# Soft mixture-of-experts phase: a crossbar DMA transpose added to the sync queue's start-up sequence

A Trainium2 kernel in raw Bass, reviewed for correctness before it was run.

## The reference

~~~python
import numpy as np
import jax
import jax.numpy as jnp
def _softmax(x, axis=-1):
    return jax.nn.softmax(x, axis=axis)
def _gelu(x):
    return jax.nn.gelu(x, approximate=True)
def _silu(x):
    return jax.nn.silu(x)
def _sigmoid(x):
    return jax.nn.sigmoid(x)
def _layernorm(x, axis=-1, eps=1e-05):
    m = jnp.mean(x, axis=axis, keepdims=True)
    v = jnp.var(x, axis=axis, keepdims=True)
    return (x - m) / jnp.sqrt(v + eps)
def _scatter_add(tgt, idx, src, axis=0):
    return tgt.at[idx].add(src)
def _segment_sum(src, seg, n):
    return jax.ops.segment_sum(src, seg, n)
kernel_name = 'mk_flamingo_gated_d2_seqx_r4_e1defa'
def setup_inputs(seed: int=0):
    np.random.seed(seed)
    _w = jnp.asarray
    def _rec_inputs():
        import jax
        import jax.numpy as jnp
        _rk = jax.random.key(seed)
        x = 0.0003765 + 1 * jax.random.normal(jax.random.fold_in(_rk, 1), (8, 256, 512), jnp.float32)
        _lenS = 256 - jax.random.randint(jax.random.fold_in(_rk, 7), (8,), 0, max(1, 256 // 4) + 1, jnp.int32)
        _lenS2 = 256 - jax.random.randint(jax.random.fold_in(_rk, 8), (8,), 0, max(1, 256 // 4) + 1, jnp.int32)
        _ctx_2048P = jax.random.normal(jax.random.fold_in(_rk, 11), (8, 16, 512), jnp.float32)
        _ctx_2048c = jax.random.dirichlet(jax.random.fold_in(_rk, 511), 0.3 * jnp.ones((16,), jnp.float32), (8, 256))
        _ctx_2048t = jnp.einsum('bsk,bkd->bsd', _ctx_2048c, _ctx_2048P)
        _ctx_2048t = _ctx_2048t * jax.lax.rsqrt(jnp.mean(jnp.square(_ctx_2048t)) + 1e-12) * 0.953939
        ctx_2048 = -0.000292821 + 1.00034 * (_ctx_2048t + 0.3 * jax.random.normal(jax.random.fold_in(_rk, 611), (8, 256, 512), jnp.float32))
        _g = jax.random.normal(jax.random.fold_in(_rk, 9001), (2, 2), jnp.float32)
        _g = jnp.sign(_g) * jnp.maximum(jnp.abs(_g), 1.0) + (_g == 0) * 1.0
        g_xattn = _g[0]
        g_ffn = _g[1]
        return (x, ctx_2048, g_xattn, g_ffn)
    x, ctx_2048, g_xattn, g_ffn = _rec_inputs()
    def _L0_xattn_setup():
        import jax, jax.numpy as jnp
        import numpy as np
        key = jax.random.key(seed)
        k1, k2, k3, k4, k5 = jax.random.split(key, 5)
        B, D_MODEL, L = (2, 256, 512)
        HEAD_DIM = 8
        H = D_MODEL // HEAD_DIM
        return {'k': jax.random.normal(k1, (B, D_MODEL, L), dtype=jnp.float32), 'v': jax.random.normal(k2, (B, D_MODEL, L), dtype=jnp.float32), 'q': jax.random.normal(k3, (B, D_MODEL, L), dtype=jnp.float32), 'ssm_kernel': jax.random.normal(k4, (H, L), dtype=jnp.float32), 'D': jax.random.normal(k5, (H,), dtype=jnp.float32), 'head_dim': HEAD_DIM}
    _L0_xattn_all = _L0_xattn_setup()
    _L0_xattn_in = {k: v for k, v in _L0_xattn_all.items() if k in ('ssm_kernel', 'D')}
    del _L0_xattn_all
    def _L0_ffn_setup():
        import jax, jax.numpy as jnp
        import numpy as np
        B, S, H, I, E, TOP_K, NS = (2, 512, 512, 352, 8, 2, 2)
        SI = I * NS
        INIT = 0.02
        key = jax.random.key(seed)
        ks = jax.random.split(key, 9)
        f32 = jnp.float32
        return {'hidden_states': jax.random.normal(ks[0], (B, S, H), f32), 'router_w': jax.random.normal(ks[1], (E, H), f32) * INIT, 'gate_w': jax.random.normal(ks[2], (E, H, I), f32) * INIT, 'up_w': jax.random.normal(ks[3], (E, H, I), f32) * INIT, 'down_w': jax.random.normal(ks[4], (E, I, H), f32) * INIT, 's_gate_w': jax.random.normal(ks[5], (H, SI), f32) * INIT, 's_gate_b': jnp.zeros((SI,), f32), 's_up_w': jax.random.normal(ks[6], (H, SI), f32) * INIT, 's_up_b': jnp.zeros((SI,), f32), 's_down_w': jax.random.normal(ks[7], (SI, H), f32) * INIT, 's_down_b': jnp.zeros((H,), f32)}
    _L0_ffn_all = _L0_ffn_setup()
    _L0_ffn_in = {k: v for k, v in _L0_ffn_all.items() if k in ('router_w', 'gate_w', 'up_w', 'down_w', 's_gate_w', 's_gate_b', 's_up_w', 's_up_b', 's_down_w', 's_down_b')}
    del _L0_ffn_all
    def _L1_xattn_setup():
        import jax, jax.numpy as jnp
        import numpy as np
        EPS = 1e-06
        NUM_HEADS = 16
        def _feature_map(x):
            return jnp.where(x > 0, x + 1.0, jnp.exp(x))
        key = jax.random.key(seed)
        ks = jax.random.split(key, 7)
        B, L, S, D = (4, 1024, 1024, 512)
        sc = 1.0 / np.sqrt(D)
        return {'query': jax.random.normal(ks[0], (B, L, D), jnp.float32), 'kv': jax.random.normal(ks[1], (B, S, D), jnp.float32), 'Wq': jax.random.normal(ks[2], (D, D), jnp.float32) * sc, 'Wg': jax.random.normal(ks[3], (D, D), jnp.float32) * sc, 'bg': jnp.ones((D,), jnp.float32), 'Wkv': jax.random.normal(ks[4], (2 * D, D), jnp.float32) * sc, 'Wo': jax.random.normal(ks[5], (D, D), jnp.float32) * sc}
    _L1_xattn_all = _L1_xattn_setup()
    _L1_xattn_in = {k: v for k, v in _L1_xattn_all.items() if k in ('Wq', 'Wg', 'bg', 'Wkv', 'Wo')}
    del _L1_xattn_all
    def _L1_ffn_setup():
        import jax, jax.numpy as jnp
        import numpy as np
        LN_EPS = 1e-05
        L2_EPS = 1e-12
        def _l2norm(v, axis):
            n = jnp.sqrt(jnp.sum(v * v, axis=axis, keepdims=True))
            return v / jnp.maximum(n, L2_EPS)
        key = jax.random.key(seed)
        ks = jax.random.split(key, 4)
        B, N, D, E, S, H = (8, 512, 512, 16, 128, 128)
        x = jax.random.normal(ks[0], (B, N, D), dtype=jnp.float32)
        mu = jax.random.normal(ks[1], (D, E, S), dtype=jnp.float32) / np.sqrt(D)
        W1 = jax.random.normal(ks[2], (E, D, H), dtype=jnp.float32) * np.sqrt(2.0 / D)
        W2 = jax.random.normal(ks[3], (E, H, D), dtype=jnp.float32) * np.sqrt(2.0 / (H + D))
        return {'x': x, 'gamma': jnp.ones((D,), jnp.float32), 'beta': jnp.zeros((D,), jnp.float32), 'mu': mu, 'scale': jnp.ones((1,), jnp.float32), 'W1': W1, 'b1': jnp.zeros((E, H), jnp.float32), 'W2': W2, 'b2': jnp.zeros((E, D), jnp.float32)}
    _L1_ffn_all = _L1_ffn_setup()
    _L1_ffn_in = {k: v for k, v in _L1_ffn_all.items() if k in ('gamma', 'beta', 'mu', 'scale', 'W1', 'b1', 'W2', 'b2')}
    del _L1_ffn_all
    return {'x': x, 'ctx_2048': ctx_2048, 'g_xattn': g_xattn, 'g_ffn': g_ffn, 'L0_xattn_ssm_kernel': _L0_xattn_in['ssm_kernel'], 'L0_xattn_D': _L0_xattn_in['D'], 'L0_ffn_router_w': _L0_ffn_in['router_w'], 'L0_ffn_gate_w': _L0_ffn_in['gate_w'], 'L0_ffn_up_w': _L0_ffn_in['up_w'], 'L0_ffn_down_w': _L0_ffn_in['down_w'], 'L0_ffn_s_gate_w': _L0_ffn_in['s_gate_w'], 'L0_ffn_s_gate_b': _L0_ffn_in['s_gate_b'], 'L0_ffn_s_up_w': _L0_ffn_in['s_up_w'], 'L0_ffn_s_up_b': _L0_ffn_in['s_up_b'], 'L0_ffn_s_down_w': _L0_ffn_in['s_down_w'], 'L0_ffn_s_down_b': _L0_ffn_in['s_down_b'], 'L1_xattn_Wq': _L1_xattn_in['Wq'], 'L1_xattn_Wg': _L1_xattn_in['Wg'], 'L1_xattn_bg': _L1_xattn_in['bg'], 'L1_xattn_Wkv': _L1_xattn_in['Wkv'], 'L1_xattn_Wo': _L1_xattn_in['Wo'], 'L1_ffn_gamma': _L1_ffn_in['gamma'], 'L1_ffn_beta': _L1_ffn_in['beta'], 'L1_ffn_mu': _L1_ffn_in['mu'], 'L1_ffn_scale': _L1_ffn_in['scale'], 'L1_ffn_W1': _L1_ffn_in['W1'], 'L1_ffn_b1': _L1_ffn_in['b1'], 'L1_ffn_W2': _L1_ffn_in['W2'], 'L1_ffn_b2': _L1_ffn_in['b2']}
def reference(x, ctx_2048, g_xattn, g_ffn, L0_xattn_ssm_kernel, L0_xattn_D, L0_ffn_router_w, L0_ffn_gate_w, L0_ffn_up_w, L0_ffn_down_w, L0_ffn_s_gate_w, L0_ffn_s_gate_b, L0_ffn_s_up_w, L0_ffn_s_up_b, L0_ffn_s_down_w, L0_ffn_s_down_b, L1_xattn_Wq, L1_xattn_Wg, L1_xattn_bg, L1_xattn_Wkv, L1_xattn_Wo, L1_ffn_gamma, L1_ffn_beta, L1_ffn_mu, L1_ffn_scale, L1_ffn_W1, L1_ffn_b1, L1_ffn_W2, L1_ffn_b2):
    import jax
    import jax.numpy as jnp
    def _L0_xattn_ref(k, v, q, ssm_kernel, D, head_dim):
        import jax, jax.numpy as jnp
        import numpy as np
        B, HD, L = k.shape
        H = HD // head_dim
        fft_size = 2 * L
        k_ = k.reshape(B, H, head_dim, L)
        v_ = v.reshape(B, H, head_dim, L)
        q_ = q.reshape(B, H, head_dim, L)
        kv = jnp.einsum('bhil,bhjl->bijhl', k_, v_)
        kv_f = jnp.fft.rfft(kv, n=fft_size)
        kernel_f = jnp.fft.rfft(ssm_kernel, n=fft_size)
        y = jnp.fft.irfft(kv_f * kernel_f, n=fft_size)[..., :L]
        out = y + kv * D[None, None, None, :, None]
        out = jnp.einsum('bijhl,bhil->bjhl', out, q_)
        out = jnp.transpose(out, (0, 2, 1, 3)).reshape(B, H * head_dim, L)
        return out.astype(k.dtype)
    def _L0_ffn_ref(hidden_states, router_w, gate_w, up_w, down_w, s_gate_w, s_gate_b, s_up_w, s_up_b, s_down_w, s_down_b):
        import jax, jax.numpy as jnp
        import numpy as np
        B, S, H, I, E, TOP_K, NS = (2, 512, 512, 352, 8, 2, 2)
        SI = I * NS
        INIT = 0.02
        b, s, h = hidden_states.shape
        x = hidden_states.reshape(-1, h)
        T = x.shape[0]
        num_experts = router_w.shape[0]
        logits = x @ router_w.T
        probs = jax.nn.softmax(logits.astype(jnp.float32), axis=-1)
        topk_w, topk_idx = jax.lax.top_k(probs, TOP_K)
        topk_w = topk_w / jnp.sum(topk_w, axis=-1, keepdims=True)
        combine = jnp.zeros((T, num_experts), probs.dtype)
        combine = combine.at[jnp.arange(T)[:, None], topk_idx].add(topk_w)
        def expert_step(acc, ws):
            gw, uw, dw, ce = ws
            out = jax.nn.silu(x @ gw) * (x @ uw) @ dw
            return (acc + ce[:, None].astype(out.dtype) * out, None)
        moe_out, _ = jax.lax.scan(expert_step, jnp.zeros_like(x), (gate_w, up_w, down_w, combine.T))
        shared = jax.nn.silu(x @ s_gate_w + s_gate_b) * (x @ s_up_w + s_up_b) @ s_down_w + s_down_b
        return (moe_out + shared).reshape(b, s, h)
    def _L1_xattn_ref(query, kv, Wq, Wg, bg, Wkv, Wo):
        import jax, jax.numpy as jnp
        import numpy as np
        EPS = 1e-06
        NUM_HEADS = 16
        def _feature_map(x):
            return jnp.where(x > 0, x + 1.0, jnp.exp(x))
        B, L, D = query.shape
        S = kv.shape[1]
        H = NUM_HEADS
        hd = D // H
        q = query @ Wq.T
        gate = jax.nn.sigmoid(query @ Wg.T + bg)
        kvp = kv @ Wkv.T
        k, v = jnp.split(kvp, 2, axis=-1)
        q = _feature_map(q.reshape(B, L, H, hd).transpose(0, 2, 1, 3))
        k = _feature_map(k.reshape(B, S, H, hd).transpose(0, 2, 1, 3))
        v = v.reshape(B, S, H, hd).transpose(0, 2, 1, 3)
        kv_summary = jnp.einsum('bhsd,bhse->bhde', k, v)
        k_sum = k.sum(axis=-2)
        z = 1.0 / (jnp.einsum('bhld,bhd->bhl', q, k_sum)[..., None] + EPS)
        attn = jnp.einsum('bhld,bhde->bhle', q, kv_summary) * z
        attn = attn.transpose(0, 2, 1, 3).reshape(B, L, D)
        out = attn * gate @ Wo.T
        return out
    def _L1_ffn_ref(x, gamma, beta, mu, scale, W1, b1, W2, b2):
        import jax, jax.numpy as jnp
        import numpy as np
        LN_EPS = 1e-05
        L2_EPS = 1e-12
        def _l2norm(v, axis):
            n = jnp.sqrt(jnp.sum(v * v, axis=axis, keepdims=True))
            return v / jnp.maximum(n, L2_EPS)
        B, N, D = x.shape
        _, E, S = mu.shape
        mean = jnp.mean(x, axis=-1, keepdims=True)
        var = jnp.mean(jnp.square(x - mean), axis=-1, keepdims=True)
        x_ln = (x - mean) / jnp.sqrt(var + LN_EPS) * gamma + beta
        x_n = _l2norm(x_ln, -1) * scale
        mu_n = _l2norm(mu, 0)
        logits = jnp.einsum('bnd,des->bnes', x_n, mu_n)
        dispatch = jax.nn.softmax(logits, axis=1)
        combine = jax.nn.softmax(logits.reshape(B, N, E * S), axis=-1)
        slot_in = jnp.einsum('bnd,bnes->besd', x_ln, dispatch)
        h = jax.nn.gelu(jnp.einsum('besd,edh->besh', slot_in, W1) + b1[None, :, None, :], approximate=False)
        slot_out = jnp.einsum('besh,ehd->besd', h, W2) + b2[None, :, None, :]
        out = jnp.einsum('bsd,bns->bnd', slot_out.reshape(B, E * S, D), combine)
        return out
    x = x + jnp.tanh(g_xattn[0]) * _L0_xattn_ref(ctx_2048, ctx_2048, _layernorm(x, axis=-1), L0_xattn_ssm_kernel, L0_xattn_D, 8)
    x = x + jnp.tanh(g_ffn[0]) * _L0_ffn_ref(_layernorm(x, axis=-1), L0_ffn_router_w, L0_ffn_gate_w, L0_ffn_up_w, L0_ffn_down_w, L0_ffn_s_gate_w, L0_ffn_s_gate_b, L0_ffn_s_up_w, L0_ffn_s_up_b, L0_ffn_s_down_w, L0_ffn_s_down_b)
    x = x + jnp.tanh(g_xattn[1]) * _L1_xattn_ref(_layernorm(x, axis=-1), ctx_2048, L1_xattn_Wq, L1_xattn_Wg, L1_xattn_bg, L1_xattn_Wkv, L1_xattn_Wo)
    x = x + jnp.tanh(g_ffn[1]) * _L1_ffn_ref(_layernorm(x, axis=-1), L1_ffn_gamma, L1_ffn_beta, L1_ffn_mu, L1_ffn_scale, L1_ffn_W1, L1_ffn_b1, L1_ffn_W2, L1_ffn_b2)
    return x
_drawn_inputs = setup_inputs
def setup_inputs(seed=0):
    import zlib
    import numpy as np
    out = dict(_drawn_inputs(seed))
    spreads = {'g_ffn': (-1.0, 0.6),
     'L0_ffn_s_gate_b': (0.0, 0.8),
     'L0_ffn_s_up_b': (0.0, 0.8),
     'L0_ffn_s_down_b': (0.0, 2.0),
     'L1_xattn_bg': (1.0, 0.6),
     'L1_ffn_gamma': (1.0, 0.6),
     'L1_ffn_beta': (0.0, 0.8),
     'L1_ffn_b1': (0.0, 2.0),
     'L1_ffn_b2': (0.0, 2.0)}
    factors = {'L0_ffn_router_w': 8.0,
     'L0_ffn_gate_w': 8.0,
     'L0_ffn_up_w': 8.0,
     'L0_ffn_down_w': 8.0,
     'L0_ffn_s_gate_w': 8.0,
     'L0_ffn_s_up_w': 8.0,
     'L0_ffn_s_down_w': 8.0,
     'L1_xattn_Wq': 8.0,
     'L1_xattn_Wg': 8.0,
     'L1_xattn_Wkv': 6.678,
     'L1_xattn_Wo': 6.82,
     'L1_ffn_mu': 64.0,
     'L1_ffn_W1': 8.0,
     'L1_ffn_W2': 8.0}
    for name, (base, spread) in spreads.items():
        noise = np.random.default_rng([zlib.crc32(name.encode()), seed]).standard_normal(out[name].shape)
        drawn = base * np.exp(spread * noise) if base else spread * noise
        out[name] = jnp.asarray(drawn.astype(out[name].dtype))
    for name, factor in factors.items():
        out[name] = (out[name] * factor).astype(out[name].dtype)
    return out
~~~

## The kernel before

This version passed the check below.

Parts that the change does not touch are left out, as marked.

~~~python
from contextlib import ExitStack, contextmanager
import numpy as np
import concourse.bass as bass
from concourse import mybir
F32, F16, I32 = mybir.dt.float32, mybir.dt.float16, mybir.dt.int32
ACT = mybir.ActivationFunctionType
ALU = mybir.AluOpType
AX = mybir.AxisListType
P = 128
B, N, D = 8, 256, 512
T = B * N
TT = T // P
KD = D // P
CH = 4 * P
NCH = T // CH
SSM_H, SSM_I = 32, 8
PAIRS = SSM_I * (SSM_I + 1) // 2
GH = 16
GROUPS = SSM_H // GH
LN_EPS = 1e-5
@contextmanager
def phase(nc):
    with nc.cleanup_on_exit(), ExitStack() as stack:
        yield stack
def opener(nc, stack):
    def sb(name, shape, dt=F32):
        return stack.enter_context(nc.sbuf_tensor(name, shape, dt))
    def ps(name, shape, dt=F32):
        return stack.enter_context(nc.psum_tensor(name, shape, dt))
    def sem(name):
        return nc.alloc_semaphore(name)
# ... lines 32 to 37 left out
class LayerNorm:
# ... lines 39 to 47 left out
    def statistics(self, nc, dve, rows, c):
        for t in range(self.tiles):
            self.tile(nc, rows, t)
# ... lines 51 to 78 left out
STEPS = SSM_H // 2
GSTEPS = STEPS // 2
PAIRED = 2 * B * PAIRS
SLOTS_T = 9
RUN = 8 * SLOTS_T
WRAP = SSM_I + 4
# ... lines 85 to 90 left out
def conv_stage(nc, k, x, ctx, ssm_reversed, ssm_d, g_xattn, g_ffn, ssm_split, x1):
    PAD = D + P
    with phase(nc) as st:
# ... lines 94 to 99 left out
        T_BUFS, M_BUFS, RING = 2, 3, 3
# ... lines 101 to 248 left out
        def _(dve):
# ... lines 250 to 305 left out
            def normalise(n):
# ... lines 307 to 309 left out
                for t in range(4):
                    ln.tile(nc, half, t)
# ... lines 312 to 391 left out
E, I_MOE = 8, 352
I_SH = 704
MK = -(-I_MOE // P)
SK = -(-I_SH // P)
TILES = (2 * T + E * (P - 1)) // P
SLOTS = TILES * P
def rows_of(width, m):
    return min(P, width - m * P)
def shared_phase(nc, k, w, x1, xn_out, x1s, router_t, gate, up, s_gate, s_gate_b, s_up, s_up_b, s_down, s_down_b):
    with phase(nc) as st:
# ... lines 402 to 441 left out
        NP = len(pieces)
# ... lines 443 to 624 left out
def route_phase(nc, k, w, down):
    C = 2 * TT
    with phase(nc) as st:
# ... lines 628 to 649 left out
        DOWN_BUFS, BY_POOL = 4, 6
# ... lines 651 to 712 left out
        def _(dve):
# ... lines 714 to 719 left out
            V = nc.vector
# ... lines 721 to 775 left out
def expert_phase(nc, k, w, xn, y_out):
    U = 3
    assert TILES % U == 0
    MT = MK - 1
    TAIL = I_MOE - MT * P
    with phase(nc) as st:
# ... lines 782 to 796 left out
        BODY = 2 * U
        PEEL = 9
        LOOPS = (TILES - PEEL) // BODY
# ... lines 800 to 920 left out
QUAD = P // HD1
XATTN_EPS = 1e-6
RING = 8
KV_SCALE = 1.0 / N
def xattn_phase(nc, k, x1s, y_rows, ctx, wq_t, wg_t, bg_cols, wkv_t, wo_t, x3):
    with phase(nc) as st:
        sb, ps, sem = opener(nc, st)
        X_BUFS = 3
# ... lines 929 to 937 left out
        ct = tuple(sb(f"a_ct_{q}", [P, KD, CH], F16) for q in ("hi", "lo"))
        xt = tuple(sb(f"a_xt_{q}", [P, KD, CH], F16) for q in ("hi", "lo"))
        low, low_exp = sb("a_low", [P, 2, D]), sb("a_low_exp", [P, 2, D])
        feat = sb("a_feat", [P, 2, D])
# ... lines 942 to 969 left out
        NP = len(pieces)
# ... lines 971 to 986 left out
        READ = {"TC": (c_lo, 4), "TX": (x_lo, 4), "K": (feat_done, 8), "Q": (feat_done, 8), "V": (v_lo_done, 4), "G": (gate_exp, 4),
                "SM": (kv_done, 4), "AT": (weighted_done, 8), "OUT": (out_read, 4)}
        SECOND = {"KF": "K", "QF": "Q"}
# ... lines 990 to 1064 left out
        def _(act):
            A = nc.scalar.activation
            def step(c, op, n, bank):
# ... lines 1068 to 1072 left out
                if op == "TX":
                    act.wait_ge(x_turned, c * 4 + n + 1)
                    if c:
                        act.wait_ge(g_done, c * 4)
                    A(xt[0][:, :, n * P:(n + 1) * P], ring[:, bank, :].rearrange("p (k i) -> p k i", i=P), ACT.Copy).then_inc(x_hi, 1)
                if op == "WS":
                    act.wait_ge(w_loaded[n % 2], (n // 2 + 1) * 16)
# ... lines 1080 to 1120 left out
        def _(dve):
            V = nc.vector
# ... lines 1123 to 1131 left out
            def step(c, op, n, bank):
                if op == "CB":
# ... lines 1134 to 1143 left out
                    ln.tile(nc, x2[:, u], n)
# ... lines 1145 to 1155 left out
                if op in ("TC", "TX"):
                    hi_done, lo_done, dst = (c_hi, c_lo, ct) if op == "TC" else (x_hi, x_lo, xt)
                    tok = slice(n * P, (n + 1) * P)
                    dve.wait_ge(hi_done, c * 4 + n + 1)
# ... lines 1160 to 1217 left out
        def _(pe):
# ... lines 1219 to 1227 left out
            def step(c, op, n, bank):
# ... lines 1229 to 1245 left out
                    last.then_inc(v_done if o else k_done, 1)
                if op in ("Q", "G"):
                    wt, made = (wq, q_done) if op == "Q" else (wg, g_done)
                    pe.wait_ge(x_lo, c * 4 + 4)
                    pe.wait_ge(w_lo, 4 if op == "Q" else 6)
                    for b in range(KD):
                        last = three(ring[:, bank, :], [a[:, b, n * P:(n + 1) * P] for a in wt], [a[:, b, :] for a in xt], b == 0, b == KD - 1)
                    last.then_inc(made, 1)
                if op == "SM":
                    b, half = divmod(n, 2)
                    pe.wait_ge(feat_lo, c * 8 + 4)
                    pe.wait_ge(v_lo_done, c * 4 + 4)
                    pe.wait_ge(mask_made, 1)
                    for q in range(2):
                        m = half * 2 + q
                        full, half_ = slice(q * N, (q + 1) * N), slice(q * N, q * N + P)
                        for t in (2 * b, 2 * b + 1):
                            kh, kl = (a[:, t, m * P:(m + 1) * P] for a in (k_hi, k_lo))
                            mm(ring[:, bank, full], kh, v_hi[:, t, m, :], start=(t == 2 * b), stop=False)
                            mm(ring[:, bank, half_], kh, v_lo[:, t, m, :], start=False, stop=False)
                            last = mm(ring[:, bank, full], kl, v_hi[:, t, m, :], start=False, stop=(t == 2 * b + 1))
                    last.then_inc(sum_done, 1)
                if op == "AT":
                    b, m = divmod(n, KD)
                    pe.wait_ge(feat_lo, c * 8 + 8)
                    pe.wait_ge(kv_lo_done, c * 2 + b + 1)
                    qs = [a[:, m, b * N:(b + 1) * N] for a in (q_hi, q_lo)]
                    for o in range(2):
                        last = three(ring[:, bank, o * N:(o + 1) * N], [a[:, b, m, o, :] for a in (kv_hi, kv_lo)], qs, True, True)
                    last.then_inc(mix_done, 1)
                if op == "OUT":
                    pe.wait_ge(a_lo_done, c * 8 + (n // 2 + 1) * 4)
                    pe.wait_ge(w_lo, NP)
                    for m in range(KD):
                        last = three(ring[:, bank, :], [a[:, m, n * P:(n + 1) * P] for a in (a_hi, a_lo)],
                                     [a[:, m, :] for a in wo], m == 0, m == KD - 1)
                    last.then_inc(out_done, 1)
            run(step)
EXPERTS2, SLOTS2, HID2 = 16, 128, 128
ES = EXPERTS2 * SLOTS2
NJ = ES // D
JE = D // SLOTS2
L2_EPS = 1e-12
BIAS_ROWS = 64 + EXPERTS2
def soft_moe_phase(nc, k, w, x3, gamma, beta, mu, scale, w1, b1, w2, b2, out):
    with phase(nc) as st:
        sb, ps, sem = opener(nc, st)
        ln1, ln2 = LayerNorm(sb, sem, "s1", 2), LayerNorm(sb, sem, "s2", 2)
        gam, bet = sb("s_gamma", [P, D]), sb("s_beta", [P, D])
        scl, b1_rows = sb("s_scale", [P, 1]), sb("s_b1", [P, ES])
        b2s = sb("s_b2", [EXPERTS2, D])
        b2q, part_q = sb("s_b2q", [BIAS_ROWS, D], F16), sb("s_part_q", [BIAS_ROWS, 2, P], F16)
        x_ln, x_res = sb("s_xln", [P, 2, D]), sb("s_res", [P, 2, D])
        waste = sb("s_waste", [P, 2, D], F16)
        squares, l2, rs = sb("s_squares", [P, 2]), sb("s_l2", [P, 2]), sb("s_rs", [P, 2])
        xt = tuple(sb(f"s_xt_{q}", [P, KD, N], F16) for q in ("hi", "lo"))
        lg = sb("s_lg", [P, 2, ES])
        top, low = sb("s_top", [P, 2, NJ]), sb("s_low", [P, 2])
        slot_top, slot_low = sb("s_slot_top", [P, 4, 2]), sb("s_slot_low", [P, 4, 2])
        slot_sum, slot_inv = sb("s_slot_sum", [P, EXPERTS2]), sb("s_slot_inv", [P, EXPERTS2])
        dt = sb("s_dt", [P, 2, 2, N])
        ed = tuple(sb(f"s_ed_{q}", [P, 2, ES], F16) for q in ("hi", "lo"))
        et = tuple(sb(f"s_et_{q}", [P, EXPERTS2, N], F16) for q in ("hi", "lo"))
        part = sb("s_part", [P, 2, EXPERTS2])
        rn = sb("s_rn", [P, 2])
        xw = tuple(sb(f"s_xw_{q}", [P, 2, ES], F16) for q in ("hi", "lo"))
        h32 = sb("s_h32", [P, D])
        hp = tuple(sb(f"s_h_{q}", [P, 2, D], F16) for q in ("hi", "lo"))
        G_BUFS = 3
        g = tuple(sb(f"s_g_{q}", [P, G_BUFS, D], F16) for q in ("hi", "lo"))
        ones = sb("s_ones", [P, 1])
        mu_inv = sb("s_mu_inv", [P, NJ, JE])
        mu_in = [e[:, :, :].rearrange("p a b -> p (a b)").bitcast(F32).rearrange("p (k d) -> p k d", k=KD) for e in (*et, *ed)]
        mu_square = [a[:, 0:2, :].rearrange("p u d -> p (u d)").bitcast(F32) for a in (*hp, *g)]
        PIECES, BUFS = EXPERTS2, 4
        PAIRS2 = EXPERTS2 // 2
        piece_in = [a[:, 8 * i:8 * i + 8, :].rearrange("p e i -> p (e i)").bitcast(F32) for a in et for i in range(2)]
        ring = ps("s_ring", [P, 6, D])
        acc = ps("s_acc", [P, 2, D])
        names = ("small", "b1_loaded", "b2_loaded", "ones_made", "b2_hi", "b2_lo", "mu_squared", "mu_summed", "mu_rooted", "mu_floored", "mu_inverted", "mu_spread", "mu_scaled", "mu_hi", "mu_lo",
                 "piece_hi", "piece_lo", "x_loaded", "res_loaded", "x1_done", "x_affine", "x_gamma", "xln_done", "squared",
                 "l2_done", "l2_floored", "l2_inverted", "rs_done", "turned", "xt_hi", "xt_lo",
                 "logits", "lg_out", "top_done", "top_all", "low_done", "d_turned", "slot_top_done", "slot_low_done", "dt_exp",
                 "slot_inverted", "u_turned", "ed_hi", "ed_lo", "e_done", "part_done",
                 "zn_done", "zn_inv", "rn_done", "part_turned", "part_hi", "part_lo", "et_turned", "et_hi", "et_lo",
                 "z_done", "xw_hi", "xw_lo", "h_done", "h_scaled", "h_act", "h_hi", "h_lo", "g_done", "g_hi", "g_lo",
                 "c_done", "out_done", "stored")
        S = {n: sem(f"s_{n}") for n in names}
        mu_loaded = [sem(f"s_mu_loaded{j}") for j in range(NJ)]
        piece_loaded = [sem(f"s_piece_loaded{u}") for u in range(BUFS)]
        block = st.enter_context(nc.Block())
        x_d, out_d = (a.rearrange("(c p) d -> p c d", p=P) for a in (x3, out))
        def ops(op, first, end, nxt=0):
            return [(nxt, op, n) for n in range(first, end)]
        TURNS = ES * 2 // (4 * P)
        def softmax_in(n):
            return ((ops("U", n - 3, n - 2, 1) if n >= 3 else []) + (ops("F", n - 1, n, 1) if 1 <= n <= TURNS else [])
                    + (ops("W", n - 2, n - 1, 1) if 2 <= n <= TURNS + 1 else []) + (ops("D", n, n + 1, 1) if n < TURNS else []))
        def normalise(nxt):
            return [(nxt, op, 0) for op in ("N1a", "N1b", "N2a", "N2b", "N3a", "N3b")]
        def late(op, n):
            return ops(op, n, n + 1, 1)
        def H(n):
            return ops("H", n, n + 1)
        def gelu(n):
            return ops("HG", n, n + 1)
        def split_h(n):
            return ops("HH", n, n + 1)
        def G(n):
            return ops("G", n, n + 1)
        def C(n):
            return ops("C", 2 * n, 2 * n + 2)
        def one(op, n, nxt=1):
            return ops(op, n, n + 1, nxt)
        def normalised(nxt):
            return [[o] for o in normalise(nxt)]
        N1a, N1b, N2a, N2b, N3a, N3b = normalised(2)
        body = (ops("X", 0, 2, 1) + H(0) + ops("B", 0, 1) + gelu(0) + late("L", 0) + split_h(0) + H(1) + gelu(1) + late("L", 1) + split_h(1)
                + G(0) + G(1) + late("L", 2) + H(2) + gelu(2) + N1a + C(0) + G(2) + N1b + late("L", 3) + N2a + split_h(2) + C(1) + G(3) + N2b
                + H(3) + gelu(3) + late("L", 4) + split_h(3) + softmax_in(0) + C(2) + G(4) + late("L", 5) + N3a + C(3) + G(5) + softmax_in(1)
                + late("L", 6) + softmax_in(2) + C(4) + softmax_in(3) + G(6) + late("L", 7) + softmax_in(4) + C(5) + softmax_in(5) + G(7) + C(6)
                + N3b + softmax_in(6) + C(7) + ops("OUT", 0, 1) + late("Z", 0) + softmax_in(7) + ops("E", 0, 2, 1) + late("Z", 1)
                + softmax_in(8) + ops("E", 2, 4, 1) + late("Z", 2) + ops("T", 0, 2, 1) + softmax_in(9) + ops("E", 4, 6, 1) + late("Z", 3)
                + ops("T", 2, 4, 1) + softmax_in(10) + ops("E", 6, 8, 1) + late("Z", 4) + ops("T", 4, 6, 1) + late("Z", 5) + ops("T", 6, 8, 1)
                + late("Z", 6) + late("Z", 7))
        def split(first, end):
            return ops("P", first, end, 1)
        def L(*ns):
            return [o for n in ns for o in late("L", n)]
        def Z(n):
            return late("Z", n)
        F1a, F1b, F2a, F2b, F3a, F3b = normalised(1)
        before = (F1a + F1b + F2a + F2b + one("MA", 0) + one("MR", 0) + ops("X", 0, 2, 1) + one("BC", 0) + one("MA", 1) + F3a + one("MH", 0) + one("MR", 1)
                  + F3b + one("BC", 1) + one("MA", 2) + L(0) + one("MH", 1) + one("MR", 2) + L(1) + one("BC", 2) + one("MA", 3) + one("MH", 2)
                  + one("MR", 3) + L(2) + one("BC", 3) + L(3) + one("MH", 3) + N1a + split(0, 2) + L(4) + N1b + one("B2", 0) + L(5) + N2a + L(6) + N2b
                  + split(2, 4) + L(7) + Z(0) + softmax_in(0) + N3a + Z(1) + softmax_in(1) + softmax_in(2) + split(4, 6) + Z(2)
                  + N3b + softmax_in(3) + Z(3) + softmax_in(4) + ops("E", 0, 2, 1) + split(6, 8) + Z(4) + softmax_in(5) + ops("E", 2, 4, 1) + split(8, 9)
                  + Z(5) + softmax_in(6) + ops("E", 4, 6, 1) + split(9, 10) + Z(6) + softmax_in(7) + ops("E", 6, 8, 1) + split(10, 11)
                  + Z(7) + softmax_in(8) + split(11, 12) + softmax_in(9) + split(12, 14) + softmax_in(10) + split(14, 16) + ops("T", 0, TURNS, 1))
        without_norm = [op for op in body if op[0] < 2]
        last = [op for op in body if not op[0]]
        READ = {"MA": ("mu_rooted", NJ), "BC": ("mu_scaled", NJ), "X": ("xt_lo", 2), "L": ("lg_out", 2 * NJ), "D": ("dt_exp", TURNS), "U": ("ed_lo", TURNS), "T": ("et_lo", TURNS),
                "Z": ("xw_lo", 2 * NJ), "H": ("h_scaled", NJ), "G": ("g_lo", EXPERTS2 // 2)}
        SECOND = {"F": "D", "MR": "MA"}
        RING = 6
        def placed(ops_, uses):
            uses, result, home = list(uses), [], {}
            for nxt, op, n in ops_:
                bank = prev = None
                if op == "skip":
                    uses.append(uses[-RING])
                    continue
                if op in READ:
                    bank, prev = len(uses) % RING, uses[-RING]
                    uses.append((nxt, op, n))
                    home[nxt, op, n] = bank
                elif op in SECOND:
                    bank = home[nxt, SECOND[op], n]
                result.append((nxt, op, n, bank, prev))
            return result, [use and (use[0] - 1, *use[1:]) for use in uses[-RING:]]
        taken = sum(op in READ for _, op, _ in before)
        start, carry = placed(before, [None] * (2 * RING - taken % RING))
        first_ops, carry = placed(body, carry)
        loop_ops, loop_carry = placed(body, carry)
        tail_ops, _ = placed(without_norm, loop_carry)
        last_ops, _ = placed(last, loop_carry)
        assert loop_carry == carry and sum(op in READ or op == "skip" for _, op, _ in body) % RING == 0
        def run(eng, step):
            def go(b, ops_):
                for nxt, op, n, bank, prev in ops_:
                    step(b + nxt, op, n, bank, prev and (b + prev[0], prev[1], prev[2]))
            go(-1, start)
            go(0, first_ops)
            with eng.Fori(1, B - 2) as b:
                go(b, loop_ops)
            go(B - 2, tail_ops)
            go(B - 1, last_ops)
        def count(b, per_batch, n):
            return b * per_batch + (n + 1)
        def reusable(b, per_batch, n):
            return b * per_batch + max(n - 1, 0)
        def later(b):
            return not (isinstance(b, int) and b == 0)
        @block.sync
        def _(sp):
            sp.dma_start(x_ln[:, :, :], x_d[:, 0:2, :]).then_inc(S["x_loaded"], 16)
            for dst, src in ((gam, gamma), (bet, beta), (scl, scale)):
                sp.dma_start(dst[:, :], src.partition_broadcast(P)).then_inc(S["small"], 16)
            mu_d = mu.rearrange("(p k) s -> p k s", p=P)
            w1_d, w2_d = w1.rearrange("e (p k) h -> p e (k h)", p=P), w2.rearrange("e h d -> h e d")
            def load_piece(n):
                if n < BUFS:
                    sp.wait_ge(S["mu_lo"], n // 2 + 1)
                else:
                    sp.wait_ge(S["piece_lo"], n - BUFS + 1)
                src = w1_d[:, 2 * n:2 * n + 2, :] if n < PAIRS2 else w2_d[:, 2 * (n - PAIRS2):2 * (n - PAIRS2) + 2, :]
                sp.dma_start(piece_in[n % BUFS].rearrange("p (e d) -> p e d", e=2), src).then_inc(piece_loaded[n % BUFS], 16)
            def load_rows(b):
                sp.wait_ge(S["turned"], b * 2)
                sp.wait_ge(S["squared"], b * 2)
                sp.dma_start(x_ln[:, :, :], x_d[:, bass.ds(b * 2, 2), :]).then_inc(S["x_loaded"], 16)
            def batch(b, ahead=True):
                if later(b):
                    sp.wait_ge(S["stored"], b * 16)
                sp.dma_start(x_res[:, :, :], x_d[:, bass.ds(b * 2, 2), :]).then_inc(S["res_loaded"], 16)
                if ahead:
                    load_rows(b + 2)
                sp.wait_ge(S["out_done"], b * 2 + 2)
                sp.dma_start(out_d[:, bass.ds(b * 2, 2), :], x_res[:, :, :]).then_inc(S["stored"], 16)
            for j in range(NJ):
                sp.dma_start(mu_in[j], mu_d[:, :, j * D:(j + 1) * D]).then_inc(mu_loaded[j], 16)
            sp.dma_start(b2s[:, :], b2).then_inc(S["b2_loaded"], 16)
            load_rows(1)
            for n in range(PAIRS2):
                load_piece(n)
            sp.dma_start(b1_rows[:, :], b1.rearrange("e h -> (e h)").partition_broadcast(P)).then_inc(S["b1_loaded"], 16)
            for n in range(PAIRS2, PIECES):
                load_piece(n)
            batch(0)
            with sp.Fori(1, B - 2) as b:
                batch(b)
            batch(B - 2, ahead=False)
            batch(B - 1, ahead=False)
            sp.wait_ge(S["stored"], B * 16)
        def parts_of(n):
            if n < PAIRS2:
                return [a[:, :, 2 * n:2 * n + 2, :] for a in w.w1]
            return [a[:, 2 * (n - PAIRS2):2 * (n - PAIRS2) + 2, :] for a in w.w2]
        def as_part(piece, n):
            return piece.rearrange("p (e k h) -> p k e h", e=2, k=KD) if n < PAIRS2 else piece.rearrange("p (e d) -> p e d", e=2)
        @block.gpsimd
        def _(pool):
            def step(b, op, n, bank, prev):
                if op == "P":
                    pool.wait_ge(S["piece_hi"], n + 1)
                    hi, lo = parts_of(n)
                    nc.gpsimd.tensor_tensor(lo, as_part(piece_in[n % BUFS], n), hi, ALU.subtract).then_inc(S["piece_lo"], 1)
                if op == "N2b":
                    for t in range(2):
                        pool.wait_ge(S["x_affine"], count(b, 2, t))
                        nc.gpsimd.tensor_tensor(x_ln[:, t, :], x_ln[:, t, :], gam[:, :], ALU.mult).then_inc(S["x_gamma"], 1)
                    for t in range(2):
                        pool.wait_ge(S["x_gamma"], count(b, 2, t))
                        nc.gpsimd.tensor_tensor(x_ln[:, t, :], x_ln[:, t, :], bet[:, :], ALU.add).then_inc(S["xln_done"], 1)
                if op == "HH":
                    pool.wait_ge(S["h_hi"], count(b, NJ, n))
                    nc.gpsimd.tensor_tensor(hp[1][:, n % 2, :], h32[:, :], hp[0][:, n % 2, :], ALU.subtract).then_inc(S["h_lo"], 1)
            nc.gpsimd.memset(ones[:, :], 1.0).then_inc(S["ones_made"], 1)
            nc.gpsimd.memset(b2q[:, :], 0.0).then_inc(S["ones_made"], 1)
            nc.gpsimd.memset(part_q[:, :, :], 0.0).then_inc(S["ones_made"], 1)
            pool.wait_ge(S["small"], 16 * 3)
            run(pool, step)
        @block.scalar
        def _(act):
            A = nc.scalar.activation
            def step(b, op, n, bank, prev):
                if op == "P":
                    act.wait_ge(piece_loaded[n % BUFS], (n // BUFS + 1) * 16)
                    A(parts_of(n)[0], as_part(piece_in[n % BUFS], n), ACT.Copy).then_inc(S["piece_hi"], 1)
                if op == "MA":
                    act.wait_ge(mu_loaded[n], 16)
                    if n:
                        act.wait_ge(S["mu_summed"], n)
                    for c in range(KD):
                        A(mu_square[c], mu_in[n][:, c, :], ACT.Square).then_inc(S["mu_squared"], 1)
                if op == "MR":
                    act.wait_ge(S["mu_summed"], n + 1)
                    A(mu_inv[:, n, :], ring[:, bank, 0:JE], ACT.Sqrt).then_inc(S["mu_rooted"], 1)
                if op == "MH":
                    act.wait_ge(S["mu_scaled"], n + 1)
                    A(w.mu[0][:, :, n * D:(n + 1) * D], mu_in[n], ACT.Copy).then_inc(S["mu_hi"], 1)
                if op == "B2":
                    act.wait_ge(S["ones_made"], 3)
                    act.wait_ge(S["b2_loaded"], 16)
                    A(b2q[0:EXPERTS2, :], b2s[:, :], ACT.Copy).then_inc(S["b2_hi"], 1)
                    A(b2q[32:32 + EXPERTS2, :], b2s[:, :], ACT.Copy).then_inc(S["b2_hi"], 1)
                if op == "N1a":
                    ln1.root(nc, act, b)
                if op == "N2a":
                    ln2.root(nc, act, b)
                if op == "N3a":
                    if later(b):
                        act.wait_ge(S["l2_done"], b)
                    for t in range(2):
                        act.wait_ge(S["xln_done"], count(b, 2, t))
                        A(waste[:, t, :], x_ln[:, t, :], ACT.Square, accum_out=squares[:, t:t + 1]).then_inc(S["squared"], 1)
                    act.wait_ge(S["squared"], count(b, 2, 1))
                    if later(b):
                        act.wait_ge(S["l2_inverted"], b)
                    A(l2[:, :], squares[:, :], ACT.Sqrt).then_inc(S["l2_done"], 1)
                if op == "X":
                    act.wait_ge(S["turned"], count(b, 2, n))
                    if later(b):
                        act.wait_ge(S["z_done"], b * (2 * NJ))
                    A(xt[0][:, :, n * P:(n + 1) * P], ring[:, bank, :].rearrange("p (k i) -> p k i", i=P), ACT.Copy).then_inc(S["xt_hi"], 1)
                if op == "L":
                    j, t = divmod(n, 2)
                    act.wait_ge(S["logits"], count(b, 2 * NJ, n))
                    if later(b):
                        act.wait_ge(S["et_turned"], b * TURNS)
                        act.wait_ge(S["part_done"], b * (2 * NJ))
                    act.wait_ge(S["rs_done"], b + 1)
                    A(lg[:, t, j * D:(j + 1) * D], ring[:, bank, :], ACT.Copy, scale=rs[:, t:t + 1]).then_inc(S["lg_out"], 1)
                if op == "F":
                    act.wait_ge(S["slot_low_done"], count(b, TURNS, n))
                    if later(b) or n >= 2:
                        act.wait_ge(S["u_turned"], reusable(b, TURNS, n))
                    for e in range(2):
                        last_ = A(dt[:, n % 2, e, :], ring[:, bank, e * N:(e + 1) * N], ACT.Exp, bias=slot_low[:, n % 4, e:e + 1],
                                  accum_out=slot_sum[:, 2 * n + e:2 * n + e + 1])
                    last_.then_inc(S["dt_exp"], 1)
                if op == "U":
                    act.wait_ge(S["u_turned"], count(b, TURNS, n))
                    if isinstance(b, int) and b == 0:
                        act.wait_ge(S["mu_lo"], NJ)
                    if later(b):
                        act.wait_ge(S["h_done"], b * NJ - NJ + (n // 2 + 1))
                    A(ed[0][:, :, 2 * n * P:(2 * n + 2) * P], ring[:, bank, :].rearrange("p (t s) -> p t s", t=2), ACT.Copy
                      ).then_inc(S["ed_hi"], 1)
                if op == "E":
                    j, t = divmod(n, 2)
                    act.wait_ge(S["low_done"], b * 2 + 2)
                    act.wait_ge(S["d_turned"], count(b, TURNS, 2 * j + 1))
                    A(lg[:, t, j * D:(j + 1) * D], lg[:, t, j * D:(j + 1) * D], ACT.Exp, bias=low[:, t:t + 1]).then_inc(S["e_done"], 1)
                if op == "T":
                    act.wait_ge(S["et_turned"], count(b, TURNS, n))
                    if isinstance(b, int) and b == 0:
                        act.wait_ge(S["piece_lo"], PIECES)
                    if later(b):
                        act.wait_ge(S["g_done"], b * TURNS - TURNS + (n + 1))
                    A(et[0][:, 2 * n:2 * n + 2, :], ring[:, bank, :].rearrange("p (e i) -> p e i", e=2), ACT.Copy).then_inc(S["et_hi"], 1)
                if op == "Z":
                    j, t = divmod(n, 2)
                    act.wait_ge(S["z_done"], count(b, 2 * NJ, n))
                    if later(b):
                        act.wait_ge(S["h_done"], b * NJ - NJ + (j + 1))
                    A(xw[0][:, t, j * D:(j + 1) * D], ring[:, bank, :], ACT.Copy).then_inc(S["xw_hi"], 1)
                if op == "HG":
                    act.wait_ge(S["h_scaled"], count(b, NJ, n))
                    A(h32[:, :], h32[:, :], ACT.Gelu).then_inc(S["h_act"], 1)
                if op == "G":
                    act.wait_ge(S["g_done"], count(b, TURNS, n))
                    if later(b) or n >= G_BUFS:
                        act.wait_ge(S["c_done"], b * EXPERTS2 + max(2 * (n - G_BUFS) + 2, 0))
                    A(g[0][:, n % G_BUFS, :], ring[:, bank, :], ACT.Copy).then_inc(S["g_hi"], 1)
            nc.scalar.preload_act_table(ACT.Sqrt)
            run(act, step)
        @block.vector
        def _(dve):
            V = nc.vector
            def step(b, op, n, bank, prev):
                if op == "MR":
                    inv = mu_inv[:, n, :]
                    dve.wait_ge(S["mu_rooted"], n + 1)
                    V.tensor_scalar(inv, inv, L2_EPS, None, ALU.max).then_inc(S["mu_floored"], 1)
                    dve.wait_ge(S["mu_floored"], n + 1)
                    V.reciprocal(inv, inv).then_inc(S["mu_inverted"], 1)
                if op == "BC":
                    dve.wait_ge(S["mu_spread"], n + 1)
                    V.tensor_tensor(mu_in[n], mu_in[n], ring[:, bank, :].unsqueeze(1).to_broadcast([P, KD, D]), ALU.mult).then_inc(S["mu_scaled"], 1)
                if op == "MH":
                    slots = slice(n * D, (n + 1) * D)
                    dve.wait_ge(S["mu_hi"], n + 1)
                    V.tensor_tensor(w.mu[1][:, :, slots], mu_in[n], w.mu[0][:, :, slots], ALU.subtract).then_inc(S["mu_lo"], 1)
                if op == "B2":
                    dve.wait_ge(S["b2_hi"], 1)
                    V.tensor_tensor(b2q[64:BIAS_ROWS, :], b2s[:, :], b2q[0:EXPERTS2, :], ALU.subtract).then_inc(S["b2_lo"], 1)
                if op == "N1a":
                    dve.wait_ge(S["x_loaded"], b * 16 + 16)
                    for t in range(2):
                        ln1.tile(nc, x_ln, t)
                    ln1.variance(nc, dve, b)
                if op == "N1b":
                    ln1.inverse(nc, dve, b)
                    for t in range(2):
                        V.tensor_scalar(x_ln[:, t, :], x_ln[:, t, :], ln1.mean[:, t:t + 1], ln1.rstd[:, t:t + 1], ALU.subtract,
                                        ALU.mult).then_inc(S["x1_done"], 1)
                if op == "N2a":
                    dve.wait_ge(S["x1_done"], b * 2 + 2)
                    for t in range(2):
                        ln2.tile(nc, x_ln, t)
# ... lines 1627 to 1643 left out
                if op == "X":
                    dve.wait_ge(S["xt_hi"], count(b, 2, n))
                    tok = slice(n * P, (n + 1) * P)
                    V.tensor_tensor(xt[1][:, :, tok], ring[:, bank, :].rearrange("p (k i) -> p k i", i=P), xt[0][:, :, tok], ALU.subtract
                                    ).then_inc(S["xt_lo"], 1)
                if op == "L":
# ... lines 1650 to 1696 left out
                if op == "T":
                    dve.wait_ge(S["et_hi"], count(b, TURNS, n))
                    V.tensor_tensor(et[1][:, 2 * n:2 * n + 2, :], ring[:, bank, :].rearrange("p (e i) -> p e i", e=2),
                                    et[0][:, 2 * n:2 * n + 2, :], ALU.subtract).then_inc(S["et_lo"], 1)
                if op == "Z":
                    j, t = divmod(n, 2)
# ... lines 1703 to 1705 left out
                if op == "H":
                    dve.wait_ge(S["h_done"], count(b, NJ, n))
                    dve.wait_ge(S["slot_inverted"], b * TURNS + 2 * n + 2)
                    if isinstance(b, int) and b == 0:
                        dve.wait_ge(S["b1_loaded"], 16)
                    if later(b) or n:
                        dve.wait_ge(S["h_lo"], b * NJ + n)
# ... lines 1713 to 1734 left out
        def _(pe):
# ... lines 1736 to 1740 left out
            def step(b, op, n, bank, prev):
# ... lines 1742 to 1762 left out
                if op == "L":
# ... lines 1764 to 1768 left out
                    for c in range(KD):
                        last_ = three(ring[:, bank, :], [a[:, c, tok] for a in xt], [a[:, c, j * D:(j + 1) * D] for a in w.mu],
                                      c == 0, c == KD - 1)
                    last_.then_inc(S["logits"], 1)
# ... lines 1773 to 1800 left out
                if op == "Z":
# ... lines 1802 to 1806 left out
                    for c in range(KD):
                        last_ = three(ring[:, bank, :], [a[:, c, tok] for a in xt],
                                      [a[:, c, j * JE:(j + 1) * JE, :].rearrange("p e h -> p (e h)") for a in w.w1], c == 0, c == KD - 1)
                    last_.then_inc(S["z_done"], 1)
# ... lines 1811 to 1819 left out
                if op == "G":
                    pe.wait_ge(S["h_lo"], b * NJ + n // 2 + 1)
                    pe.wait_ge(S["et_lo"], count(b, TURNS, n))
                    for e in range(2):
                        s = (n % 2 * 2 + e) * HID2
                        last_ = three(ring[:, bank, e * N:(e + 1) * N], [a[:, n // 2 % 2, s:s + HID2] for a in hp],
                                      [a[:, 2 * n + e, :] for a in et], True, True)
                    last_.then_inc(S["g_done"], 1)
                if op == "C":
                    if n == 0:
                        pe.wait_ge(S["part_hi"], b * 2 + 2)
                        pe.wait_ge(S["part_lo"], b + 1)
                        if isinstance(b, int) and b == 0:
                            pe.wait_ge(S["piece_lo"], PIECES)
                            pe.wait_ge(S["b2_hi"], 2)
                            pe.wait_ge(S["b2_lo"], 1)
                        for t in range(2):
                            mm(acc[:, t, :], part_q[:, t, :], b2q[:, :], start=True, stop=False)
# ... lines 1838 to 1846 left out
def transformer(nc, a, out):
    F, X = "L0_ffn_", "L1_xattn_"
    def scratch(name, shape, dt=F32):
        return nc.dram_tensor(name, shape, dt).ap()
# ... lines 1851 to 1853 left out
    with ExitStack() as whole:
# ... lines 1855 to 1875 left out
        with ExitStack() as st:
# ... lines 1877 to 1881 left out
            F = "L1_ffn_"
# ... lines 1883 to 1889 left out
def kernel(**inputs):
# ... lines 1891 to 1905 left out
    for name, value in a.items():
        value = np.ascontiguousarray(value)
        arrays[f"in_{name}"] = value
        args[name] = nc.dram_tensor(f"in_{name}", value.shape, mybir.dt.from_np(value.dtype), kind="ExternalInput").ap()
    out = nc.dram_tensor("out", (T, D), F32, kind="ExternalOutput").ap()
# ... lines 1911 to 1914 left out
~~~

## The change

At the start of the soft mixture-of-experts phase, the sync queue additionally issues a DMA transpose of the first half of the fp16 high part of the transposed activations, `xt[0][:, 0:2, :]`, into a [128, 4, 128] corner of `et[0]`. The transfer is held until `b2_lo` shows that the bias table has been split. By that point in the start-up order, the activations of batch 0 have been written. Completion is counted on the existing `b1_loaded` semaphore, so no new semaphore is needed.

~~~diff
--- before.py
+++ after.py
@@ -1432,8 +1432,10 @@
             for dst, src in ((gam, gamma), (bet, beta), (scl, scale)):
                 sp.dma_start(dst[:, :], src.partition_broadcast(P)).then_inc(S["small"], 16)
             mu_d = mu.rearrange("(p k) s -> p k s", p=P)
             w1_d, w2_d = w1.rearrange("e (p k) h -> p e (k h)", p=P), w2.rearrange("e h d -> h e d")
+            sp.wait_ge(S["b2_lo"], 1)
+            sp.dma_start_transpose(et[0][:, 0:4, 0:P], xt[0][:, 0:2, :].rearrange("p a b -> p (a b)")).then_inc(S["b1_loaded"], 16)
             def load_piece(n):
                 if n < BUFS:
                     sp.wait_ge(S["mu_lo"], n // 2 + 1)
                 else:
~~~

## The check

The check is the build for the chip, then a run in the instruction-level simulator with its race detector on. The run must end, and the outputs must be finite and agree with the reference within bounds. The ways it can end:

A. it passes
B. a data race: two accesses to the same memory (SBUF, PSUM or DRAM) that nothing orders, a PSUM bank conflict among them
C. a semaphore race: a wait that different increments can meet, or an increment or clear that is not ordered with a wait and can change what the wait sees
D. deadlock or hang: instructions wait on each other for ever, whether the build finds the cycle, the simulator stops, or the run times out
E. NaN or inf turns up in an output or on the way
F. wrong values: finite, but they differ from the reference by more than the check allows
G. a read of memory that was never written or still holds another tile's data, or an access out of bounds
H. the build refuses the kernel: no space, an operand or instruction that the hardware rules do not allow, or a check of the builder such as low-precision accumulation
I. the chip stops the program with an error

## The review, before the run

**Order on the sync queue.** SP is one in-order instruction stream. After the change it does the following:
1. It issues the `x_ln` load and the three `small` loads.
2. It runs `sp.wait_ge(S["b2_lo"], 1)`.
3. It issues the transpose.
4. Only then does it issue the four `mu_in[j]` loads, `sp.dma_start(b2s[:, :], b2).then_inc(S["b2_loaded"], 16)`, `load_rows(1)`, the pieces and `b1_rows`.

Everything after step 2 depends on `b2_lo` reaching 1.

**Who raises `b2_lo`.** The one increment shown is in the DVE op `B2`: `V.tensor_tensor(b2q[64:BIAS_ROWS, :], ...).then_inc(S["b2_lo"], 1)`, after `dve.wait_ge(S["b2_hi"], 1)`. `b2_hi` comes from ACT's `B2`, which first runs `act.wait_ge(S["b2_loaded"], 16)`. The only DMA that raises `b2_loaded` is the `b2s` load, which sits behind SP's new wait. The cycle is SP waits `b2_lo`, DVE waits `b2_hi`, ACT waits `b2_loaded`, and that load is behind SP's wait.

**A second cycle through the same wait.** In `before`, `one("B2", 0)` follows all four `MA`, `MR`, `BC` and `MH` ops. ACT's `MA` 0 needs `act.wait_ge(mu_loaded[n], 16)`, and the `mu_in[0]` load is also behind the wait. ACT therefore stops at `MA` 0 and never reaches `B2`.

**How far each engine gets.**
- `x_loaded` reaches 16 and `small` reaches 48, so `N1a` to `N2b` of batch 0 can run.
- ACT then holds at `mu_loaded[0]` = 0.
- DVE's `MR` 0 needs `mu_rooted`, which ACT raises only after `mu_summed`. That sum needs the squares of `MA` 0.
- Pool makes its memsets and the `N2b` work, then waits on `piece_hi` at its first `P`.
- SP holds at `b2_lo` = 0.

No shown instruction outside these waits can raise `b2_lo`. A stale nonzero value at entry is not plausible. The version before relied on the same semaphore starting at zero, through `pe.wait_ge(S["b2_lo"], 1)`.

**Faults that would matter only past the wait.**
- `b1_loaded` would gain 32 in all. By its count alone, `dve.wait_ge(S["b1_loaded"], 16)` would then no longer show that `b1_rows` has landed.
- `et[0]` is the storage of `mu_in[0]`, and of `piece_in[0]` and `piece_in[1]`. The transpose destination covers entries 0 to 3, inside `piece_in[0]`, and nothing orders the transpose against the `mu_in[0]` load into the same storage.
- Neither point is reached, because the transpose is never issued.

**Build rules for the transpose.**
- Both sides are F16, and the Trainium skill's DMA page limits the crossbar path to 2-byte types.
- It is issued from SP (hardware descriptors) and writes SBUF, as that page requires.
- The partition count of 128 is a multiple of 16.
- `xt[0][:, 0:2, :]` is two full rows of 256, so it merges cleanly to [128, 512]. The destination is [128, 4, 128], so the element counts agree: 65,536 on each side.
- A stricter shape rule in the builder cannot be ruled out from the text, and that is the only real alternative.

**Checked and safe.**
- No tensor or PSUM bank is added, so space is unchanged.
- Earlier phases are untouched and have their own semaphores.
- ACT's `X` writes `xt[0]` before `B2` in `before`, so the source would have been written had the wait been met. An uninitialised read is not the first failure.
- Numerics are unchanged in code, and no output of this phase is produced.

The place that deserves the least trust is `sp.wait_ge(S["b2_lo"], 1)`, because it stands ahead of the loads that `b2_lo` depends on.

Chances: A 1%, B 1%, C 2%, D 91%, E 0%, F 0%, G 1%, H 4%, I 0%.

Forecast: D

## The result

The version deadlocked.

~~~text
DeadlockException: Deadlock detected!
simulate(): machine quiescent with 69 timeline(s) still parked — deadlock:
  core 0 I-11741: parked on SemWait { wait: SyncWait { sync_type: semaphore, id: 117, ant_name: Some("s_b2_lo"), wait_mode: sem_ge_imm, wait_value: Some(1), wait_reg: None }, receive_overhead_ns: 0 }
  core 0 I-11845: parked on SemWait { wait: SyncWait { sync_type: semaphore, id: 127, ant_name: Some("s_piece_hi"), wait_mode: sem_ge_imm, wait_value: Some(1), wait_reg: None }, receive_overhead_ns: 35 }
  core 0 I-11847: parked on DeviceAcquire { device: Engine { engine: Pool, component: WAIT_STAGE }, role: OTHER, parts: DeviceParts { mask: 65535, mode: 0 } }
  core 0 I-11849: parked on DeviceAcquire { device: Engine { engine: Pool, component: WAIT_STAGE }, role: OTHER, parts: DeviceParts { mask: 65535, mode: 0 } }
  core 0 I-11851: parked on DeviceAcquire { device: Engine { engine: Pool, component: WAIT_STAGE }, role: OTHER, parts: DeviceParts { mask: 65535, mode: 0 } }
  core 0 I-11853: parked on DeviceAcquire { device: Engine { engine: Pool, component: WAIT_STAGE }, role: OTHER, parts: DeviceParts { mask: 65535, mode: 0 } }
  core 0 I-11855: parked on DeviceAcquire { device: Engine { engine: Pool, component: WAIT_STAGE }, role: OTHER, parts: DeviceParts { mask: 65535, mode: 0 } }
  core 0 I-11857: parked on DeviceAcquire { device: Engine { engine: Pool, component: WAIT_STAGE }, role: OTHER, parts: DeviceParts { mask: 65535, mode: 0 } }
  core 0 I-11859: parked on DeviceAcquire { device: Engine { engine: Pool, component: WAIT_STAGE }, role: OTHER, parts: DeviceParts { mask: 65535, mode: 0 } }
  core 0 I-11861: parked on DeviceAcquire { device: Engine { engine: Pool, component: WAIT_STAGE }, role: OTHER, parts: DeviceParts { mask: 65535, mode: 0 } }
  core 0 I-11869: parked on DeviceAcquire { device: Engine { engine: Pool, component: ISSUE_QUEUE }, role: OTHER, parts: DeviceParts { mask: 65535, mode: 0 } }
  core 0 I-11965: parked on SemWait { wait: SyncWait { sync_type: semaphore, id: 181, ant_name: Some("s_mu_loaded0"), wait_mode: sem_ge_imm, wait_value: Some(16), wait_reg: None }, receive_overhead_ns: 8 }
  core 0 I-11966: parked on DeviceAcquire { device: Engine { engine: Activation, component: WAIT_STAGE }, role: OTHER, parts: DeviceParts { mask: 65535, mode: 0 } }
  core 0 I-11967: parked on DeviceAcquire { device: Engine { engine: Activation, component: WAIT_STAGE }, role: OTHER, parts: DeviceParts { mask: 65535, mode: 0 } }
  core 0 I-11968: parked on DeviceAcqu
~~~

## The repair

A later version passed the same check. Against the failing version:

~~~diff
--- before.py
+++ after.py
@@ -1427,20 +1427,18 @@
         def later(b):
             return not (isinstance(b, int) and b == 0)
         @block.sync
         def _(sp):
             sp.dma_start(x_ln[:, :, :], x_d[:, 0:2, :]).then_inc(S["x_loaded"], 16)
             for dst, src in ((gam, gamma), (bet, beta), (scl, scale)):
                 sp.dma_start(dst[:, :], src.partition_broadcast(P)).then_inc(S["small"], 16)
             mu_d = mu.rearrange("(p k) s -> p k s", p=P)
             w1_d, w2_d = w1.rearrange("e (p k) h -> p e (k h)", p=P), w2.rearrange("e h d -> h e d")
-            sp.wait_ge(S["b2_lo"], 1)
-            sp.dma_start_transpose(et[0][:, 0:4, 0:P], xt[0][:, 0:2, :].rearrange("p a b -> p (a b)")).then_inc(S["b1_loaded"], 16)
             def load_piece(n):
                 if n < BUFS:
                     sp.wait_ge(S["mu_lo"], n // 2 + 1)
                 else:
                     sp.wait_ge(S["piece_lo"], n - BUFS + 1)
                 src = w1_d[:, 2 * n:2 * n + 2, :] if n < PAIRS2 else w2_d[:, 2 * (n - PAIRS2):2 * (n - PAIRS2) + 2, :]
                 sp.dma_start(piece_in[n % BUFS].rearrange("p (e d) -> p e d", e=2), src).then_inc(piece_loaded[n % BUFS], 16)
             def load_rows(b):
                 sp.wait_ge(S["turned"], b * 2)
@@ -1463,18 +1461,20 @@
             sp.dma_start(b1_rows[:, :], b1.rearrange("e h -> (e h)").partition_broadcast(P)).then_inc(S["b1_loaded"], 16)
             for n in range(PAIRS2, PIECES):
                 load_piece(n)
             batch(0)
             with sp.Fori(1, B - 2) as b:
                 batch(b)
             batch(B - 2, ahead=False)
             batch(B - 1, ahead=False)
             sp.wait_ge(S["stored"], B * 16)
+            sp.dma_start_transpose(et[0][:, 0:4, 0:P], xt[0][:, 0:2, :].rearrange("p a b -> p (a b)")).then_inc(S["b1_loaded"], 16)
+            sp.wait_ge(S["b1_loaded"], 32)
         def parts_of(n):
             if n < PAIRS2:
                 return [a[:, :, 2 * n:2 * n + 2, :] for a in w.w1]
             return [a[:, 2 * (n - PAIRS2):2 * (n - PAIRS2) + 2, :] for a in w.w2]
         def as_part(piece, n):
             return piece.rearrange("p (e k h) -> p k e h", e=2, k=KD) if n < PAIRS2 else piece.rearrange("p (e d) -> p e d", e=2)
         @block.gpsimd
         def _(pool):
             def step(b, op, n, bank, prev):
~~~

## Which parts matter

Each of these was run through the same check:

- only the part of the repair at lines 1436 to 1437 (from `sp.wait_ge(S["b2_lo"], 1)`) of the failing version: passed the check
- only the part of the repair at lines 1472 to 1472 (from `def parts_of(n):`) of the failing version: deadlocked, as before

## Why

The fault is `sp.wait_ge(S["b2_lo"], 1)`, placed on the sync queue ahead of loads without which `b2_lo` can never rise.

In code order on SP, the waiter comes first. SP issues the `x_ln` load and three `small` loads, then reaches the wait. Behind it stand the transpose, the four `mu_in[j]` loads, the `b2s` load, `load_rows(1)` and the piece loads.

The holder is the DVE op `B2`, the only increment of `b2_lo` shown. It runs after `dve.wait_ge(S["b2_hi"], 1)`. ACT raises `b2_hi` in its own `B2`, after `act.wait_ge(S["b2_loaded"], 16)`. The DMA that raises `b2_loaded` is the `b2s` load, behind SP's wait. So SP waits for DVE, DVE for ACT, and ACT for SP.

ACT does not even get that far. In `before`, `one("MA", 0)` precedes `one("B2", 0)`. ACT's `MA` 0 needs `act.wait_ge(mu_loaded[n], 16)`, and the `mu_in[0]` load is also behind the wait.

The message agrees:
- I-11741 is parked on `s_b2_lo` at 1. The message names no engine, but the only other wait on `b2_lo` shown is PE's in op `C`, which comes after all of `before`. So this is SP.
- I-11965 is parked on `s_mu_loaded0` at 16, with Activation instructions queued behind it. This is ACT's `MA` 0.
- I-11845 is parked on `s_piece_hi` at 1, with Pool instructions queued behind it. Pool is at its first `P`, and ACT, stopped at `MA` 0, cannot supply it.

In the repair, deleting lines 1436 to 1437 of the failing version is what cures it. Run alone, that part passed. SP then issues the loads, and the chain through `MA`, `B2` and `b2_lo` has a start. It removes the cycle itself and does not merely silence the check. That run contains no transpose at all, and its code is the version before the change.

The other part, which puts the transpose after `sp.wait_ge(S["stored"], B * 16)` and adds `sp.wait_ge(S["b1_loaded"], 32)`, has nothing to do with the cure. Run alone, it deadlocked as before. It only keeps a transpose in the program. There, 16 from `b1_rows` plus 16 from the transpose make the 32 waited for, and the full repair passed. No line shown reads the transposed bytes afterwards, so that pass says nothing of their values.

Moving the wait only past the `b2s` load would not be enough, by the code (not run). `before` also places `N1a` of batch 1 and `split(0, 2)` ahead of `B2`. These need `load_rows(1)` and the first two piece loads, which would still be behind the wait.

The evidence leaves some points open. Removing only the wait and leaving the transpose at the head was not run. By the code, the transpose would then write `et[0]` with nothing ordering it against the `mu_in[0]` load into the same storage. Its 16 on `b1_loaded` would also mean that `dve.wait_ge(S["b1_loaded"], 16)` no longer shows by its count alone that `b1_rows` has landed. The message is cut off, so most of the 69 parked timelines, any on DVE or PE among them, are not visible.

## On a chip

Yes, the chip would hang as well: each engine runs its own stream and they meet only through semaphores, and no other instruction shown can raise `b2_lo`. The Trainium skill's page on debugging hangs names an unsatisfiable set of semaphore waits as a cause of kernel hangs. No run on a chip is shown.

## The review in hindsight

The review was right in cause and letter. The step that decided it was listing what SP issues after the new wait and then following `b2_lo` back through `b2_hi` and `b2_loaded` to the `b2s` load on that list. It also named the places where ACT and Pool would stop, `MA` 0 and the first `P`, and the message shows both.

One real gap: it listed two dependencies of `b2_lo` on later SP loads and stopped there. The `before` sequence puts `N1a` of batch 1 and `split(0, 2)` ahead of `one("B2", 0)`, so `load_rows(1)` and the first two pieces are needed as well. This does not change the forecast. It matters for a repair, because moving the wait just past the `b2s` load would look sufficient on the review's account and is not (not run).

## What to carry to other kernels

When a wait is added to a queue that issues loads, write down every load behind it and trace the awaited semaphore back to its sources. If any source that the awaited count needs is on that list, the queue waits for itself through the other engines. Trace the whole program order of each engine in the chain, not only the op that raises the semaphore, since ops ahead of it can need later loads too. Run the parts of a repair separately: here deleting the early wait and transfer passed alone, and adding a late transfer left the deadlock in place.
